# Expert weights of the third phase staged through a bf16 DRAM copy, token loads moved to the Activation queue, and layer-norm statistics scheduled one group later

A Trainium2 kernel in raw Bass for eight cores, reviewed for correctness before it was run.

## The reference

~~~python
import numpy as np
import jax
import jax.numpy as jnp
def _softmax(x, axis=-1):
    return jax.nn.softmax(x, axis=axis)
def _gelu(x):
    return jax.nn.gelu(x, approximate=True)
def _silu(x):
    return jax.nn.silu(x)
def _sigmoid(x):
    return jax.nn.sigmoid(x)
def _layernorm(x, axis=-1, eps=1e-5):
    m = jnp.mean(x, axis=axis, keepdims=True)
    v = jnp.var(x, axis=axis, keepdims=True)
    return (x - m) / jnp.sqrt(v + eps)
def _scatter_add(tgt, idx, src, axis=0):
    return tgt.at[idx].add(src)
def _segment_sum(src, seg, n):
    return jax.ops.segment_sum(src, seg, n)
kernel_name = 'mk_macaron_d1_jaxref_1024_676659'
def setup_inputs(seed: int = 0):
    np.random.seed(seed)
    _w = jnp.asarray
    def _L0_attn_setup():
        import jax, jax.numpy as jnp
        import numpy as np
        D_MODEL = 1024
        N_HEADS = 16
        HEAD_DIM = D_MODEL // N_HEADS
        WINDOW = 64
        HALF = WINDOW // 2
        CHUNK = WINDOW
        B, S = (4, 4096)
        key = jax.random.key(seed)
        ks = jax.random.split(key, 6)
        s = 0.02
        D = D_MODEL
        return {'x': jax.random.normal(ks[0], (B, S, D), jnp.float32), 'Wq': jax.random.normal(ks[1], (D, D), jnp.float32) * s, 'bq': jnp.zeros((D,), jnp.float32), 'Wk': jax.random.normal(ks[2], (D, D), jnp.float32) * s, 'bk': jnp.zeros((D,), jnp.float32), 'Wv': jax.random.normal(ks[3], (D, D), jnp.float32) * s, 'bv': jnp.zeros((D,), jnp.float32), 'Wo': jax.random.normal(ks[4], (D, D), jnp.float32) * s, 'bo': jnp.zeros((D,), jnp.float32)}
    _L0_attn_in = _L0_attn_setup()
    def _L0_ffn_setup():
        import jax, jax.numpy as jnp
        import numpy as np
        B, L, D = (2, 2048, 1024)
        E = 15
        H = D * 1
        K = 3
        T = 1.0
        key = jax.random.key(seed)
        ks = jax.random.split(key, 12)
        s = 0.02
        return {'x': jax.random.normal(ks[0], (B, L, D), dtype=jnp.float32), 'router_W': jax.random.normal(ks[1], (D, E), dtype=jnp.float32) * s, 'router_b': jnp.zeros((E,), dtype=jnp.float32), 'sW1': jax.random.normal(ks[2], (D, H), dtype=jnp.float32) * s, 'sb1': jnp.zeros((H,), dtype=jnp.float32), 'sW2': jax.random.normal(ks[3], (H, D), dtype=jnp.float32) * s, 'sb2': jnp.zeros((D,), dtype=jnp.float32), 'eW1': jax.random.normal(ks[4], (E, D, H), dtype=jnp.float32) * s, 'eb1': jnp.zeros((E, H), dtype=jnp.float32), 'eW2': jax.random.normal(ks[5], (E, H, D), dtype=jnp.float32) * s, 'eb2': jnp.zeros((E, D), dtype=jnp.float32)}
    _L0_ffn_in = _L0_ffn_setup()
    _d = {
        "L0_attn_x": _L0_attn_in["x"],
        "L0_attn_Wq": _L0_attn_in["Wq"],
        "L0_attn_bq": _L0_attn_in["bq"],
        "L0_attn_Wk": _L0_attn_in["Wk"],
        "L0_attn_bk": _L0_attn_in["bk"],
        "L0_attn_Wv": _L0_attn_in["Wv"],
        "L0_attn_bv": _L0_attn_in["bv"],
        "L0_attn_Wo": _L0_attn_in["Wo"],
        "L0_attn_bo": _L0_attn_in["bo"],
        "L0_ffn_router_W": _L0_ffn_in["router_W"],
        "L0_ffn_router_b": _L0_ffn_in["router_b"],
        "L0_ffn_sW1": _L0_ffn_in["sW1"],
        "L0_ffn_sb1": _L0_ffn_in["sb1"],
        "L0_ffn_sW2": _L0_ffn_in["sW2"],
        "L0_ffn_sb2": _L0_ffn_in["sb2"],
        "L0_ffn_eW1": _L0_ffn_in["eW1"],
        "L0_ffn_eb1": _L0_ffn_in["eb1"],
        "L0_ffn_eW2": _L0_ffn_in["eW2"],
        "L0_ffn_eb2": _L0_ffn_in["eb2"],
    }
    _x0 = _d["L0_attn_x"]
    _d["L0_attn_x"] = jax.random.normal(jax.random.fold_in(jax.random.key(seed), 1), (1, 16384, 1024), dtype=_x0.dtype)
    del _x0
    return _d
def reference(L0_attn_x, L0_attn_Wq, L0_attn_bq, L0_attn_Wk, L0_attn_bk, L0_attn_Wv, L0_attn_bv, L0_attn_Wo, L0_attn_bo, L0_ffn_router_W, L0_ffn_router_b, L0_ffn_sW1, L0_ffn_sb1, L0_ffn_sW2, L0_ffn_sb2, L0_ffn_eW1, L0_ffn_eb1, L0_ffn_eW2, L0_ffn_eb2):
    def _L0_attn_ref(x, Wq, bq, Wk, bk, Wv, bv, Wo, bo):
        import jax, jax.numpy as jnp
        import numpy as np
        D_MODEL = 1024
        N_HEADS = 16
        HEAD_DIM = D_MODEL // N_HEADS
        WINDOW = 64
        HALF = WINDOW // 2
        CHUNK = WINDOW
        B, S = (4, 4096)
        b, s, d = x.shape
        h, hd = (N_HEADS, HEAD_DIM)
        scale = 1.0 / np.sqrt(hd).astype(np.float32)
        q = (x @ Wq.T + bq).reshape(b, s, h, hd)
        k = (x @ Wk.T + bk).reshape(b, s, h, hd)
        v = (x @ Wv.T + bv).reshape(b, s, h, hd)
        c = CHUNK
        nb = s // c
        qc = q.reshape(b, nb, c, h, hd)
        pad = jnp.zeros((b, c, h, hd), q.dtype)
        kp = jnp.concatenate([pad, k, pad], axis=1).reshape(b, nb + 2, c, h, hd)
        vp = jnp.concatenate([pad, v, pad], axis=1).reshape(b, nb + 2, c, h, hd)
        k3 = jnp.concatenate([kp[:, :-2], kp[:, 1:-1], kp[:, 2:]], axis=2)
        v3 = jnp.concatenate([vp[:, :-2], vp[:, 1:-1], vp[:, 2:]], axis=2)
        scores = jnp.einsum('bnqhd,bnkhd->bhnqk', qc, k3) * scale
        i = jnp.arange(c)[:, None]
        j = jnp.arange(3 * c)[None, :]
        rel = j - c - i
        band = (rel >= -HALF) & (rel <= HALF)
        n = jnp.arange(nb)[:, None, None]
        keypos = n * c + (j - c)[None, :, :]
        valid = band[None, :, :] & (keypos >= 0) & (keypos < s)
        attn = jax.nn.softmax(jnp.where(valid[None, None], scores, -jnp.inf), axis=-1)
        ctx = jnp.einsum('bhnqk,bnkhd->bnqhd', attn, v3).reshape(b, s, d)
        return ctx @ Wo.T + bo
    def _L0_ffn_ref(x, router_W, router_b, sW1, sb1, sW2, sb2, eW1, eb1, eW2, eb2):
        import jax, jax.numpy as jnp
        import numpy as np
        B, L, D = (2, 2048, 1024)
        E = 15
        H = D * 1
        K = 3
        T = 1.0
        b, l, d = x.shape
        n = b * l
        xt = x.reshape(n, d)
        shared = jax.nn.relu(xt @ sW1 + sb1) @ sW2 + sb2
        logits = xt @ router_W + router_b
        probs = jax.nn.softmax(logits / T, axis=-1)
        top_p, top_i = jax.lax.top_k(probs, K)
        cw = jnp.zeros((n, E), dtype=probs.dtype)
        cw = cw.at[jnp.arange(n)[:, None], top_i].set(top_p)
        h = jax.nn.relu(jnp.einsum('nd,edh->neh', xt, eW1) + eb1)
        ye = jnp.einsum('neh,ehd->ned', h, eW2) + eb2
        routed = jnp.einsum('ned,ne->nd', ye, cw)
        return (shared + routed).reshape(b, l, d)
    x = L0_attn_x
    x = x + 0.5 * _L0_ffn_ref(_layernorm(x, axis=-1), L0_ffn_router_W, L0_ffn_router_b, L0_ffn_sW1, L0_ffn_sb1, L0_ffn_sW2, L0_ffn_sb2, L0_ffn_eW1, L0_ffn_eb1, L0_ffn_eW2, L0_ffn_eb2)
    x = x + _L0_attn_ref(_layernorm(x, axis=-1), L0_attn_Wq, L0_attn_bq, L0_attn_Wk, L0_attn_bk, L0_attn_Wv, L0_attn_bv, L0_attn_Wo, L0_attn_bo)
    x = x + 0.5 * _L0_ffn_ref(_layernorm(x, axis=-1), L0_ffn_router_W, L0_ffn_router_b, L0_ffn_sW1, L0_ffn_sb1, L0_ffn_sW2, L0_ffn_sb2, L0_ffn_eW1, L0_ffn_eb1, L0_ffn_eW2, L0_ffn_eb2)
    return x
~~~

## The kernel before

This version passed the check below.

Parts that the change does not touch are left out, as marked.

~~~python
import numpy as np
from contextlib import ExitStack
import concourse.bass as bass
import concourse.mybir as mybir
from concourse.bass_utils import run_bass_kernel_spmd
F32 = mybir.dt.float32
BF16 = mybir.dt.bfloat16
I32 = mybir.dt.int32
U32 = mybir.dt.uint32
AF = mybir.ActivationFunctionType
ALU = mybir.AluOpType
AX = mybir.AxisListType
P = 128
D = 1024
DC = 8
TOWN = 2048
HALO = 32
TX = TOWN + 2 * HALO
NE = 15
NH = 16
HD = 64
TOPK = 3
EPS = 1e-5
NEG = -1.0e9
NCORE = 8
SEQ = 16384
FAR = 1048576.0
CAP1, CAP3 = 512, 640
NB1, NB3 = NE * CAP1 // P, NE * CAP3 // P
NBX = 80
NRA, NRB, RA_EXP = 5, 3, 1
C_ID, C_UP, C_IO, C_ON = 0, 128, 256, 384
F_IO, F_VAL, F_INV, F_PIX, F_EPS = 0, 15, 32, 49, 50
NCF = 52
class Sig:
    def __init__(self, es, nc, name, book):
        self.h = es.enter_context(nc.semaphore(name))
        self.n = 0
        self.book = book.setdefault(name, {})
    def up(self, key, by=1):
        self.n += by
        self.book[key] = self.n
        return self.h, by
    def at(self, key):
        return self.h, self.book.get(key, 1)
class Mem:
    def __init__(self, nc, base):
# ... lines 48 to 50 left out
    def at(self, off, shape, dt):
        self.k += 1
        return self.nc.alloc_sbuf_tensor_at(f"m{self.k}", shape, dt, offset=off).ap()
    def take(self, shape, dt):
        sz = 1
        for d in shape[1:]:
            sz *= d
        sz *= 2 if dt == BF16 else 4
        o = self.off
        self.off = (o + sz + 31) // 32 * 32
        return self.at(o, shape, dt)
def emit(nc, book):
    x = nc.dram_tensor("x", [TX, D], F32, kind="ExternalInput").ap()
    cbt = nc.dram_tensor("cbt", [P, 512], F32, kind="ExternalInput").ap()
    cft = nc.dram_tensor("cft", [P, NCF], F32, kind="ExternalInput").ap()
    masks = nc.dram_tensor("masks", [P, 3, 192], F32, kind="ExternalInput").ap()
    WqT = nc.dram_tensor("WqT", [D, D], F32, kind="ExternalInput").ap()
    WkT = nc.dram_tensor("WkT", [D, D], F32, kind="ExternalInput").ap()
    WvT = nc.dram_tensor("WvT", [D, D], F32, kind="ExternalInput").ap()
    WoT = nc.dram_tensor("WoT", [D, D], F32, kind="ExternalInput").ap()
    colb = nc.dram_tensor("colb", [P, 24], F32, kind="ExternalInput").ap()
    bv = nc.dram_tensor("bv", [1, D], F32, kind="ExternalInput").ap()
    bo = nc.dram_tensor("bo", [1, D], F32, kind="ExternalInput").ap()
    rW = nc.dram_tensor("rW", [D, NE], F32, kind="ExternalInput").ap()
    rbias = nc.dram_tensor("rbias", [NE], F32, kind="ExternalInput").ap()
    sW1 = nc.dram_tensor("sW1", [D, D], F32, kind="ExternalInput").ap()
    sW2 = nc.dram_tensor("sW2", [D, D], F32, kind="ExternalInput").ap()
    sb2 = nc.dram_tensor("sb2", [1, D], F32, kind="ExternalInput").ap()
    eW1 = nc.dram_tensor("eW1", [NE, D, D], F32, kind="ExternalInput").ap()
    eW2 = nc.dram_tensor("eW2", [NE, D, D], F32, kind="ExternalInput").ap()
    eb1 = nc.dram_tensor("eb1", [P, DC * NE], F32, kind="ExternalInput").ap()
    eb2 = nc.dram_tensor("eb2", [NE, D], F32, kind="ExternalInput").ap()
    out = nc.dram_tensor("out", [TOWN, D], F32, kind="ExternalOutput").ap()
    zd1 = nc.dram_tensor("zd1", [TX + 1, D], BF16).ap()
    zd3 = nc.dram_tensor("zd3", [TOWN + 1, D], BF16).ap()
    Yd1 = nc.dram_tensor("Yd1", [NB1 * P, D], F32).ap()
    Yd3 = nc.dram_tensor("Yd3", [NB3 * P, D], F32).ap()
    es = ExitStack()
    with es:
        def sig(name):
            return Sig(es, nc, name, book)
        A0 = 16512
        mem = Mem(nc, A0)
        R = mem.take([P, 17, D], F32)
        RG = mem.off
        ring = mem.take([P, 4, DC, D], BF16)
        ZT0 = mem.off
        zT = mem.take([P, DC, TX], BF16)
        XB0 = mem.off
        xb = [mem.take([P, D], BF16) for _ in range(4)]
        XT0 = mem.off
        XT = mem.take([P, DC, 512], BF16)
        H0 = mem.off
        H = mem.take([P, DC, 512], BF16)
# ... lines 105 to 129 left out
        ssm = [mem.take([P, 4], F32) for _ in range(2)]
        zTr = mem.take([P, DC, HALO], BF16)
        assert mem.off <= 229344, mem.off
        ident = cb[:, C_ID:C_ID + P]
# ... lines 134 to 164 left out
        tv = rm.take([P, NE], F32)
        mx = rm.take([P, 17, 8], F32)
        mi = rm.take([P, 17, 8], U32)
        assert rm.off <= XT0 + 8192
        bank = [es.enter_context(nc.psum_tensor(f"bk{i}", [P, 512], F32)).ap() for i in range(8)]
        bankh = [b.bitcast(BF16) for b in bank]
        ld = sig("const_loaded")
        ldh = sig("const_loaded_sp")
        ld2 = sig("bias_rows_loaded")
        cs = sig("const_split")
        xs = [sig(f"x_loaded{i}") for i in range(5)]
        wl = [sig(f"w_loaded{i}") for i in range(4)]
        mvr = sig("ln_var_ready")
        sdr = sig("ln_std_ready")
        nrr = sig("ln_scale_ready")
        zr = sig("z_ready")
        zst = [sig(f"z_stored{i}") for i in range(4)]
        tdn = sig("transposed")
        tev = sig("transposed_out")
        lgd = sig("logits_done")
        lga = sig("logits_less_max")
        lge = sig("logits_exp")
        pfx = sig("prefix_ready")
        posd = sig("pos_done")
        posr = sig("pos_read")
# ... lines 190 to 214 left out
        avd = sig("ctx_done")
        avr = sig("ctx_out")
        fld = sig("proj_done")
        fla = sig("proj_out_act")
        flv = sig("proj_out_dve")
        hal = sig("halo_copied")
        units = {}
        last_user = {}
        def new_unit(tag):
            units[tag] = len(units)
        def wslot(tag):
            return ring[:, units[tag] % 4]
        def pe_need_w(pe, tag):
            u = units[tag]
            pe.wait_ge(*wl[u % 4].at(u))
        def issue_w(g, tag, src):
            u = units[tag]
            if u - 4 in last_user:
                s, key = last_user[u - 4]
                g.wait_ge(*s.at(key))
            g.dma_start(ring[:, u % 4], src.rearrange("(c p) n -> p c n", p=P)).then_inc(*wl[u % 4].up(u, 16))
        def ffn(ps, nch, early, cap, zd, Yd, nblk, subs, load_x, first_w, next_w):
            groups = [list(range(4 * q, min(4 * q + 4, nch))) for q in range((nch + 3) // 4)]
            cn = [P if j < 16 else 2 * HALO for j in range(17)]
            def gcols(g):
                w = sum(cn[j] for j in groups[g])
                return 512 * g, w
            sh = (ps, "s")
            ge = early[-1]
            last_user[units[sh + (1,)]] = (m1d, (ps, "s", ge, 7))
            last_user[units[sh + (2,)]] = (m2d, (ps, "s", ge, len(groups[ge]) - 1, 1))
            lastsub = {}
            for i, (r, b0, nb) in enumerate(subs):
                lastsub[r] = i
            for r in range(NE):
                i = lastsub[r]
                last_user[units[(ps, r, 1)]] = (m1d, (ps, i, 7))
                last_user[units[(ps, r, 2)]] = (m2d, (ps, i, subs[i][2] - 1, 1))
            tseq, hseq, yseq = {}, {}, {}
            seq = []
            ng = len(groups)
            pieces = []
            for g in early:
                pieces += [("s1", g, dh) for dh in range(8)]
                pieces += [("s2", g, b, n) for b in range(len(groups[g])) for n in range(2)]
            def piece(turned):
                if pieces and groups[pieces[0][1]][-1] <= turned:
                    seq.append(pieces.pop(0))
            seq.append(("st", 0))
            seq.append(("st", 1))
            seq.append(("z", 0))
            for j in range(nch):
                if j % 4 == 2 and j // 4 + 2 < ng:
                    seq.append(("st", j // 4 + 2))
                if j + 1 < nch:
                    seq.append(("z", j + 1))
                seq.append(("t", j))
                piece(j - 1)
                if j >= 1:
                    seq.append(("lg", j - 1))
            seq.append(("lg", nch - 1))
            for r in range(NRA):
                seq.append(("ra", r))
                piece(nch)
            seq.append(("pos", 0))
            piece(nch)
# ... lines 281 to 292 left out
            seq.append(("gt", 0))
            nsub = len(subs)
            bi = list(range(nch))
            for i in range(nsub):
                seq.append(("m1", i))
                if i + 1 < nsub:
                    seq.append(("gt", i + 1))
                seq.append(("m2", i))
                while bi and len(bi) * nsub > nch * (nsub - 1 - i):
                    seq.append(("bi", bi.pop(0)))
            ts = hs = ys = 0
            for it in seq:
# ... lines 305 to 307 left out
                elif it[0] == "gt":
                    for b in range(subs[it[1]][2]):
                        tseq[("gt", it[1], b)] = ts
                        ts += 1
# ... lines 312 to 337 left out
            IO = iota15.unsqueeze(1).broadcast_to((P, nch, NE))
# ... lines 339 to 345 left out
            def pe_prog(pe):
                for it in seq:
                    k = it[0]
                    if k == "t":
                        j = it[1]
                        n = tseq[it]
                        if j == 0 and load_x:
                            pe.wait_ge(*ld.at("end"))
                        pe.wait_ge(*zr.at((ps, j)))
                        if n >= 2:
# ... lines 356 to 427 left out
                    elif k == "m2":
                        i = it[1]
                        pe.wait_ge(*hr.at((ps, hseq[("m1", i, 7)])))
                        pe_need_w(pe, (ps, subs[i][0], 2))
                        wt = wslot((ps, subs[i][0], 2))
                        for b in range(subs[i][2]):
                            for n in range(2):
                                q = yseq[("m2", i, b, n)]
# ... lines 436 to 442 left out
                    elif k == "gt":
                        i = it[1]
                        for b in range(subs[i][2]):
                            n = tseq[("gt", i, b)]
                            pe.wait_ge(*gx[b].at((ps, i)))
# ... lines 448 to 453 left out
                    elif k == "bi":
# ... lines 455 to 457 left out
                        if n >= 2:
                            pe.wait_ge(*tev.at((ps, n - 2)))
                        pe.transpose(bankh[n % 2][0:16, 0:P], cwb[:, j, :], ident).then_inc(*tdn.up((ps, n)))
                        pe.wait_ge(*tev.at((ps, n)))
                        for h2 in range(2):
                            q = yseq[("bi", j, h2)]
                            if q >= 3:
                                pe.wait_ge(*yev.at((ps, q - 3)))
                            pe.matmul(ybank[q % 3][0:cn[j], :], cwT[:, j % 2, 0:cn[j]],
                                      biasT[0:16, 512 * h2:512 * h2 + 512],
                                      start=True, stop=True).then_inc(*m2d.up((ps, "bi", j, h2)))
            def act_prog(s):
                for it in seq:
                    k = it[0]
                    if k == "st":
                        g = it[1]
                        if g == 0 and load_x:
                            s.wait_ge(*ldh.at("end"))
                        a, b = groups[g][0], groups[g][-1] + 1
                        s.wait_ge(*mvr.at((ps, g)))
                        w = cn[a]
                        s.activation(rstd[0:w, a:b], mv[0:w, a:b, 1], AF.Sqrt,
                                     bias=epsc[0:w, :]).then_inc(*sdr.up((ps, g)))
                    elif k == "z":
                        j = it[1]
                        s.wait_ge(*nrr.at((ps, j // 4)))
                        if j >= 4:
                            s.wait_ge(*tdn.at((ps, tseq[("t", j - 4)])))
                            s.wait_ge(*zst[j % 4].at((ps, j - 4)))
                        w = cn[j]
                        s.activation(xb[j % 4][0:w, :], R[0:w, j, :], AF.Identity, bias=nmr[0:w, j:j + 1],
                                     scale=rstd[0:w, j:j + 1]).then_inc(*zr.up((ps, j)))
                    elif k == "t":
# ... lines 491 to 493 left out
                        pt = bankh[n % 2].rearrange("p (c t) -> p c t", t=P)
                        s.copy(zT[:, :, j * P:j * P + cn[j]], pt[:, :, 0:cn[j]]).then_inc(*tev.up((ps, n)))
                    elif k == "ra" and it[1] == RA_EXP:
                        s.wait_ge(*lga.at(ps))
                        s.activation(flat(ex), flat(ex), AF.Exp)
# ... lines 499 to 506 left out
                    elif k == "m1":
                        i = it[1]
                        w = P * subs[i][2]
                        for dh in range(8):
                            n = hseq[("m1", i, dh)]
                            s.wait_ge(*m1d.at((ps, i, dh)))
                            s.activation(H[:, dh, 0:w], bank[2 + n % 2][:, 0:w], AF.Relu,
                                         bias=eb1c[:, dh, subs[i][0]:subs[i][0] + 1]).then_inc(*hr.up((ps, n)))
                    elif k == "gt":
                        i = it[1]
                        for b in range(subs[i][2]):
                            n = tseq[("gt", i, b)]
                            s.wait_ge(*tdn.at((ps, n)))
# ... lines 520 to 530 left out
            def dve_prog(v):
                def bce(t):
                    return t.unsqueeze(2).broadcast_to((P, nch, NE))
                if load_x:
                    zr0 = Ys[0][0:1, 0:512]
                    v.memset(zr0, 0.0)
                    v.wait_ge(*ldh.at("end"))
                    v.tensor_scalar_mul(bqc, bqc, 0.125)
                    hi, md, lo = (XT[0:2, 2 * q:2 * q + 2, :].rearrange("p a b -> p (a b)") for q in range(3))
# ... lines 540 to 551 left out
                for it in seq:
                    k = it[0]
                    if k == "st":
                        g = it[1]
                        if load_x:
                            v.wait_ge(*xs[g].at("x"))
                        for n, j in enumerate(groups[g]):
                            w = cn[j]
# ... lines 560 to 576 left out
                    elif k == "ra" and it[1] == 0:
                        if load_x:
                            v.wait_ge(*ld2.at("end"))
                        for j in range(nch):
                            v.wait_ge(*lgd.at((ps, j)))
# ... lines 582 to 675 left out
                    elif k == "rb" and it[1] == 2:
                        inv = cf[:, F_INV:F_INV + nch].unsqueeze(1).broadcast_to((P, TOPK, nch))
                        SF, SI = Sf[:, :, 0:nch], Si[:, :, 0:nch]
# ... lines 679 to 691 left out
                    elif k == "ivd":
# ... lines 693 to 695 left out
                        A, B = Ab[j % 2], Bb[j % 2]
# ... lines 697 to 733 left out
                    elif k == "s2":
                        _, g, b, n = it
                        j = groups[g][b]
                        w = cn[j]
                        q = yseq[it]
                        v.wait_ge(*m2d.at((ps, "s", g, b, n)))
# ... lines 740 to 742 left out
                    elif k == "m2":
                        i = it[1]
                        for b in range(subs[i][2]):
                            yb = ybn[(i, b)]
                            if yb >= 2:
# ... lines 748 to 753 left out
                    elif k == "bi":
                        j = it[1]
                        w = cn[j]
                        for n in range(2):
                            q = yseq[("bi", j, n)]
                            v.wait_ge(*m2d.at((ps, "bi", j, n)))
                            dst = R[0:w, j, 512 * n:512 * n + 512]
                            v.tensor_tensor(out=dst, in0=ybank[q % 3][0:w, :], in1=dst,
                                            op=ALU.add).then_inc(*yev.up((ps, q)))
            def sp_prog(sy):
                if load_x:
                    sy.dma_start(Ys[1][0:1, :], bv).then_inc(*ldh.up("bv", 16))
                    sy.dma_start(Ys[1][1:2, :], bo).then_inc(*ldh.up("bo", 16))
                    sy.dma_start(cf, cft).then_inc(*ldh.up("cf", 16))
                    sy.dma_start(colc, colb).then_inc(*ldh.up("colc", 16))
                    sy.dma_start(rbb, rbias.partition_broadcast(P)).then_inc(*ldh.up("rbb", 16))
                    sy.dma_start(eb1c, eb1.rearrange("p (c e) -> p c e", e=NE)).then_inc(*ldh.up("end", 16))
                    for g in range(4):
                        sy.dma_start(R[:, 4 * g:4 * g + 4, :],
                                     x[512 * g:512 * g + 512, :].rearrange("(j p) d -> p j d", p=P)
                                     ).then_inc(*xs[g].up("x", 16))
                    sy.dma_start(R[0:2 * HALO, 16, :], x[TOWN:TX, :]).then_inc(*xs[4].up("x", 16))
                    sy.wait_ge(*cs.at("split"))
                    hz = Ys[0][0:1, 0:512].bitcast(BF16)
                    sy.dma_start(zd1[0:1, :], hz).then_inc(*ld2.up("z1", 16))
                    sy.dma_start(zd3[0:1, :], hz).then_inc(*ld2.up("z3", 16))
                    for row, home in ((0, 64), (1, 32)):
                        for q in range(3):
                            sy.dma_start(biasT[home + q:home + q + 1, :],
                                         XT[row:row + 1, 2 * q:2 * q + 2, :].rearrange("p a b -> p (a b)")
                                         ).then_inc(*ld2.up("end", 16))
                for j in range(nch):
                    sy.wait_ge(*zr.at((ps, j)))
                    sy.dma_start(zd[P * j + 1:P * j + 1 + cn[j], :],
                                 xb[j % 4][0:cn[j], :]).then_inc(*zst[j % 4].up((ps, j), 16))
                for i in range(nsub):
                    b0 = subs[i][1]
                    for b in range(subs[i][2]):
                        yb = ybn[(i, b)]
                        sy.wait_ge(*yev.at((ps, yseq[("m2", i, b, 1)])))
                        sy.dma_start(Yd[P * (b0 + b):P * (b0 + b + 1), :],
                                     Ys[yb % 2]).then_inc(*yst[yb % 2].up((ps, yb), 16))
                for yb in (len(ybn) - 2, len(ybn) - 1):
                    sy.wait_ge(*yst[yb % 2].at((ps, yb)))
            def pool_prog(g):
                def gather(i):
                    r, b0, nb = subs[i]
                    if i == 0:
                        g.wait_ge(*idr.at(ps))
                        for j in range(nch - 4, nch):
                            g.wait_ge(*zst[j % 4].at((ps, j)))
                            g.wait_ge(*tdn.at((ps, tseq[("t", j)])))
                    for b in range(nb):
                        if i > 0:
                            pi = max(q for q in range(i) if subs[q][2] > b)
                            g.wait_ge(*tdn.at((ps, tseq[("gt", pi, b)])))
                        g.indirect_dma_start(xb[b], None, zd, bass.IndirectOffsetOnAxis(
                            ap=idx[:, b0 + b:b0 + b + 1], axis=0)).then_inc(*gx[b].up((ps, i), 16))
                if load_x:
                    g.dma_start(cb, cbt).then_inc(*ld.up("cb", 16))
                    g.dma_start(rWb, rW.rearrange("(c p) e -> p c e", p=P)).then_inc(*ld.up("rW", 16))
                    g.dma_start(maskb, masks).then_inc(*ld.up("mask", 16))
                    g.dma_start(biasT[0:NE, :], eb2).then_inc(*ld.up("eb2", 16))
                    g.dma_start(biasT[NE:NE + 1, :], sb2).then_inc(*ld.up("end", 16))
                for n, (tag, W) in enumerate(first_w):
                    if load_x:
                        g.wait_ge(*xs[(0, 2, 4, 4)[n]].at("x"))
                    issue_w(g, tag, W)
                gather(0)
                issue_w(g, (ps, 1, 1), eW1[1])
                if nsub > 1:
                    gather(1)
                for i in range(nsub):
                    r = subs[i][0]
                    first, last = i == 0 or subs[i - 1][0] != r, lastsub[r] == i
                    if first and r + 1 < NE:
                        issue_w(g, (ps, r + 1, 2), eW2[r + 1])
                    if last and r + 2 < NE:
                        issue_w(g, (ps, r + 2, 1), eW1[r + 2])
                    if i + 2 < nsub:
                        gather(i + 2)
                for tag, W in next_w:
                    issue_w(g, tag, W)
            with nc.Block() as blk:
                blk.tensor(pe_prog)
                blk.scalar(act_prog)
                blk.vector(dve_prog)
                blk.sync(sp_prog)
                blk.gpsimd(pool_prog)
            fv = nc.values_load(flag[0:1, 0:1], min_val=0, max_val=1,
                                skip_runtime_bounds_check_because="a comparison wrote it")
            with nc.If(fv > 0):
                with nc.Block() as blk:
                    @blk.gpsimd
                    def _(g):
                        for e in range(NE):
                            if e:
                                g.wait_ge(*fbm2.at((ps, e - 1, nch - 1, 1)))
                            for m, W in ((2, eW1), (3, eW2)):
                                g.dma_start(ring[:, m], W[e].rearrange("(c p) n -> p c n", p=P)
                                            ).then_inc(*fbw.up((ps, e), 16))
                    @blk.sync
                    def _(sy):
                        sy.nop()
                    @blk.tensor
                    def _(pe):
                        n = q = 0
                        for e in range(NE):
                            pe.wait_ge(*fbw.at((ps, e)))
                            for gi in range(ng):
                                c0, w = gcols(gi)
                                for dh in range(8):
                                    if n >= 2:
                                        pe.wait_ge(*fbh.at((ps, n - 2)))
                                    for c in range(DC):
                                        mm = pe.matmul(bank[2 + n % 2][:, 0:w],
                                                       ring[:, 2, c, dh * P:(dh + 1) * P],
                                                       zT[:, c, c0:c0 + w], start=(c == 0), stop=(c == DC - 1))
                                    mm.then_inc(*fbm1.up((ps, n)))
                                    n += 1
# ... lines 874 to 908 left out
        def attention(first_w, next_w):
# ... lines 910 to 912 left out
            KT = [am.take([P, DC, 256], BF16) for _ in range(3)]
            V = [am.take([P, D], BF16) for _ in range(6)]
# ... lines 915 to 917 left out
            QT = [am.take([P, DC, 256], BF16) for _ in range(2)]
            CT = [am.take([P, DC, 256], BF16) for _ in range(2)]
            assert am.off == YS0
            esc = [am.take([P, 4, 192], BF16) for _ in range(2)]
            PT = [am.take([P, 2, 4, P], BF16) for _ in range(2)]
            assert am.off <= YS0 + 8192
            am.off = H0
            YC, YD = am.take([P, D], F32), am.take([P, D], F32)
            NU = 64
# ... lines 927 to 946 left out
            def comb1(j, q):
                n = gseq.index((j, q))
                seq.append(("ca", (j, q)))
                issue_gathers(min(n + 6, 15) if n < 12 else n + 3)
            def comb(j):
                for q in range(TOPK):
                    comb1(j, q)
            def kitem(g):
                return [("K", g, do) for do in range(8)]
            def qitem(g):
                return [("Q", g, do) for do in range(8)]
            def vitem(b):
                return [("V", b, n) for n in range(2)]
            issue_gathers(5)
            comb(16)
# ... lines 962 to 980 left out
            seq += [("t2", 2), ("t2", 3)]
            comb(5)
            seq.append(("s2a", (4, 5)))
            seq += qitem(0)
            seq += [("s2b", (4, 5)), ("z2", 4), ("z2", 5)]
            comb(6)
            seq += kitem(1)
            comb(7)
            seq.append(("s2a", (6, 7)))
            seq += vitem(2) + vitem(3)
            seq += [("t2", 4), ("t2", 5)]
            seq += [("s2b", (6, 7)), ("z2", 6), ("z2", 7)]
            for s in range(8):
                for i in range(8):
                    u = 8 * s + i
                    fa, fb = [], []
                    if i < 4:
                        if s + 1 < 8:
                            fb += qitem(s + 1)[2 * i:2 * i + 2]
                        b = 2 * s + 4 + i // 2
                        if b <= 15 or (b == 16):
                            fa += vitem(b)[i % 2:i % 2 + 1]
                    else:
                        if s + 2 <= 8:
                            fb += kitem(s + 2)[2 * (i - 4):2 * (i - 4) + 2]
                        if s >= 1:
                            b = 2 * (s - 1) + (i - 4) // 2
                            fa += [("O", b, (i - 4) % 2)]
# ... lines 1009 to 1022 left out
                    if i == 4:
                        if s + 3 < 8:
                            seq += [("t2", 2 * s + 6), ("t2", 2 * s + 7)]
                        elif s + 3 == 8:
                            seq.append(("t8", 0))
                    if i == 5 and s + 4 < 8:
                        seq.append(("s2a", (2 * s + 8, 2 * s + 9)))
                    if i == 6 and s + 4 < 8:
                        seq += [("s2b", (2 * s + 8, 2 * s + 9)), ("z2", 2 * s + 8), ("z2", 2 * s + 9)]
            seq += [("tr", NU - 1), ("av", NU - 2), ("av", NU - 1)]
# ... lines 1033 to 1052 left out
            def fbank(pe, it):
                n = fseq[it]
                if n >= 2:
                    s, key = fev[n - 2]
                    pe.wait_ge(*s.at(key))
                return 6 + n % 2
            def zt_ready(pe, g):
# ... lines 1060 to 1170 left out
            def act_prog(s):
                for it in seq:
# ... lines 1173 to 1189 left out
                    elif k == "t2":
# ... lines 1191 to 1194 left out
                        if j == 16:
                            s.copy(zTr, bk[:, :, HALO:2 * HALO])
                            s.copy(zTg[0][:, :, 0:HALO], bk[:, :, 0:HALO]).then_inc(*fla.up(it))
                        else:
                            o = HALO + P * (j % 2)
# ... lines 1200 to 1208 left out
                    elif k == "t8":
# ... lines 1210 to 1213 left out
                        s.copy(zTg[0][:, :, 0:HALO], zTg[1][:, :, 256:288])
                        s.copy(zTg[0][:, :, HALO:2 * HALO], zTr).then_inc(*hal.up("t8"))
                    elif k == "K":
                        _, g, do = it
# ... lines 1218 to 1259 left out
            def dve_prog(v):
                for it in seq:
# ... lines 1262 to 1283 left out
                    elif k == "s2b":
                        js = it[1]
                        w = P if js[0] < 16 else 64
                        a, b = js[0], js[-1] + 1
                        v.wait_ge(*sdr.at(("a", js)))
# ... lines 1289 to 1299 left out
                    elif k == "V":
                        _, b, n = it
                        w = vw(b)
                        v.wait_ge(*fld.at(it))
                        if b >= 6 and n == 0:
                            v.wait_ge(*avd.at(4 * (b - 6) + 3))
                        v.tensor_copy(V[b % 6][0:w, 512 * n:512 * n + 512],
# ... lines 1307 to 1320 left out
                                                  in_=sbk(u)[half][:, 0:384].rearrange("p (a b) -> p a b", b=192),
                                                  axis=AX.X, op=ALU.max, negate=True)
                        ins.then_inc(*mxr.up(u))
                    elif k == "nm":
                        u = it[1]
                        v.wait_ge(*exr.at(u))
                        v.reciprocal(ssm[u % 2], ssm[u % 2]).then_inc(*rcr.up(u))
            def pool_prog(g):
                for it in seq:
                    k = it[0]
                    if k == "w":
                        issue_w(g, *first_w[it[1]])
                    elif k == "cg":
                        j, q = it[1]
                        w = P if j < 16 else 64
                        bf = buf[(j, q)]
                        p0 = prev_in[(j, q)]
                        if p0 is not None:
                            g.wait_ge(*cmb.at(("a", p0)))
                        if bf == 5 and p0 is None:
                            g.wait_ge(*zr.at(("a", 16)))
                        g.indirect_dma_start(Yg[bf][0:w, :], None, Yd1, bass.IndirectOffsetOnAxis(
                            ap=Sc[0:w, q, j:j + 1], axis=0)).then_inc(*gy[bf].up(("a", (j, q)), 16))
                    elif k == "nm":
                        u = it[1]
                        g.wait_ge(*rcr.at(u))
                        g.tensor_tensor(out=esc[u % 2], in0=esc[u % 2],
                                        in1=ssm[u % 2].unsqueeze(2).broadcast_to((P, 4, 192)),
                                        op=ALU.mult).then_inc(*nrm.up(u))
                for tag, W in next_w:
                    issue_w(g, tag, W)
            with nc.Block() as blk:
                blk.tensor(pe_prog)
# ... lines 1354 to 1356 left out
                @blk.sync
                def _(sy):
                    sy.nop()
        def tail(groups, late):
            fm = Mem(nc, XB0)
# ... lines 1362 to 1366 left out
            for g in late:
                seq.append(("sm1", g))
                seq += [("c", cj.pop(0)) for _ in range(3)]
                seq.append(("sm2", g))
                seq += [("c", cj.pop(0)) for _ in range(1)]
            seq += [("c", j) for j in cj]
            lateset = [j for g in late for j in groups[g]]
# ... lines 1374 to 1451 left out
            def pool_prog(g):
# ... lines 1453 to 1456 left out
                for n in range(4, len(gq)):
                    j, q = gq[n]
                    g.wait_ge(*cmb.at(("t", n - 4)))
                    g.indirect_dma_start(Yg[n % 4], None, Yd3, bass.IndirectOffsetOnAxis(
                        ap=Sc[:, q, j:j + 1], axis=0)).then_inc(*gy[n % 4].up(("t", n), 16))
            def sp_prog(sy):
                for j in done:
                    sy.wait_ge(*cmb.at(("t", gq.index((j, TOPK - 1)))))
                    if j in lateset:
                        sy.wait_ge(*yev.at(("t", ys[(j // 4, j % 4, 1)])))
                    sy.dma_start(out[P * j:P * (j + 1), :], R[:, j, :]).then_inc(*outs.up("end", 16))
                sy.wait_ge(*outs.at("end"))
            with nc.Block() as blk:
                blk.tensor(pe_prog)
# ... lines 1471 to 1478 left out
        def ffn_units(ps):
            for m in (1, 2):
                new_unit((ps, "s", m))
            for r in range(NE):
                for m in (1, 2):
                    new_unit((ps, r, m))
        ffn_units("p1")
        for tag in ("Wk", "Wv", "Wq", "Wo"):
            new_unit(tag)
        ffn_units("p3")
        for m in (1, 2):
            new_unit(("t", "s", m))
        def ffn_first(ps):
            return [((ps, "s", 1), sW1), ((ps, "s", 2), sW2), ((ps, 0, 1), eW1[0]), ((ps, 0, 2), eW2[0])]
        ffn("p1", 17, [0, 1, 2, 3, 4], CAP1, zd1, Yd1, NB1, subs1, True,
            ffn_first("p1"), [("Wk", WkT), ("Wv", WvT)])
        attention([("Wq", WqT), ("Wo", WoT)], ffn_first("p3"))
        groups, _ = ffn("p3", 16, [0, 1], CAP3, zd3, Yd3, NB3, subs3, False,
                        [], [(("t", "s", 1), sW1), (("t", "s", 2), sW2)])
        tail(groups, [2, 3])
def build_program():
    book = {}
    emit(bass.Bass("TRN2", target_bir_lowering=False), book)
    nc = bass.Bass("TRN2", target_bir_lowering=False)
    emit(nc, book)
    return nc
def const_tables(core):
    ar = np.arange(P)
    cbt = np.zeros((P, 512), np.float32)
    cbt[:, C_ID:C_ID + P] = np.eye(P)
    cbt[:, C_UP:C_UP + P] = ar[:, None] < ar[None, :]
# ... lines 1510 to 1513 left out
    val = np.ones((P, 17), np.float32)
    val[2 * HALO:, 16] = 0.0
    if core == 0:
        val[0:HALO, 16] = 0.0
    if core == NCORE - 1:
        val[HALO:2 * HALO, 16] = 0.0
    cft[:, F_VAL:F_VAL + 17] = val
    cft[:, F_INV:F_INV + 17] = (1.0 - val) * FAR
# ... lines 1522 to 1524 left out
    kk = np.arange(192)[None, :]
    band = (kk - q >= 0) & (kk - q <= 2 * HALO)
    first = band & (kk >= HALO) if core == 0 else band
    lastm = band & (kk < P + HALO) if core == NCORE - 1 else band
    mk = np.stack([np.where(b, 0.0, NEG) for b in (first, band, lastm)], axis=1).astype(np.float32)
    return cbt, cft, np.ascontiguousarray(mk)
def prep_inputs(L0_attn_x, L0_attn_Wq, L0_attn_bq, L0_attn_Wk, L0_attn_bk,
                L0_attn_Wv, L0_attn_bv, L0_attn_Wo, L0_attn_bo,
# ... lines 1533 to 1537 left out
    def cols(b):
        return np.asarray(b, f).reshape(DC, P).T
    eb1 = np.asarray(L0_ffn_eb1, f).reshape(NE, DC, P).transpose(2, 1, 0)
    common = {
        "WqT": np.ascontiguousarray(np.asarray(L0_attn_Wq, f).T),
        "WkT": np.ascontiguousarray(np.asarray(L0_attn_Wk, f).T),
        "WvT": np.ascontiguousarray(np.asarray(L0_attn_Wv, f).T),
        "WoT": np.ascontiguousarray(np.asarray(L0_attn_Wo, f).T),
        "colb": np.ascontiguousarray(np.concatenate(
# ... lines 1547 to 1580 left out
~~~

## The change

Each expert's two weight matrices are converted once from float32 to bf16 into the DRAM tensor `wb`. The gpsimd queue does this in idle slots of phase one, of attention and of the start of phase three. Phase three then loads its expert weights from `wb` over the SP queue, at half the bytes, which frees the gpsimd queue for gathers. The token loads are issued from the Activation queue so they start alongside the constants, and each group's statistics are computed shortly before that group is normalised.

~~~diff
--- before.py
+++ after.py
@@ -82,8 +82,9 @@
     eb2 = nc.dram_tensor("eb2", [NE, D], F32, kind="ExternalInput").ap()
     out = nc.dram_tensor("out", [TOWN, D], F32, kind="ExternalOutput").ap()
     zd1 = nc.dram_tensor("zd1", [TX + 1, D], BF16).ap()
     zd3 = nc.dram_tensor("zd3", [TOWN + 1, D], BF16).ap()
+    wb = nc.dram_tensor("wb", [NE, 2, P, DC * D], BF16).ap()
     Yd1 = nc.dram_tensor("Yd1", [NB1 * P, D], F32).ap()
     Yd3 = nc.dram_tensor("Yd3", [NB3 * P, D], F32).ap()
     es = ExitStack()
     with es:
@@ -173,8 +174,10 @@
         ld2 = sig("bias_rows_loaded")
         cs = sig("const_split")
         xs = [sig(f"x_loaded{i}") for i in range(5)]
         wl = [sig(f"w_loaded{i}") for i in range(4)]
+        wh = [sig(f"wb_loaded{i}") for i in range(4)]
+        cvt = [sig(f"wb_written{e}") for e in range(NE)]
         mvr = sig("ln_var_ready")
         sdr = sig("ln_std_ready")
         nrr = sig("ln_scale_ready")
         zr = sig("z_ready")
@@ -223,18 +226,37 @@
         def new_unit(tag):
             units[tag] = len(units)
         def wslot(tag):
             return ring[:, units[tag] % 4]
+        def from_wb(tag):
+            return tag[0] == "p3" and tag[1] != "s"
         def pe_need_w(pe, tag):
             u = units[tag]
-            pe.wait_ge(*wl[u % 4].at(u))
+            if from_wb(tag):
+                pe.wait_ge(*wh[u % 4].at(u))
+            else:
+                pe.wait_ge(*wl[u % 4].at(u))
+        def convert(g, e, m, c0, cn):
+            W = (eW1, eW2)[m]
+            g.dma_start(wb[e, m].rearrange("p (c n) -> p c n", n=D)[:, c0:c0 + cn, :],
+                        W[e].rearrange("(c p) n -> p c n", p=P)[:, c0:c0 + cn, :]
+                        ).then_inc(*cvt[e].up("end", 16))
+        def load_wb(sy, tag):
+            u = units[tag]
+            _, e, m = tag
+            sy.wait_ge(*cvt[e].at("end"))
+            if u - 4 in last_user:
+                s, key = last_user[u - 4]
+                sy.wait_ge(*s.at(key))
+            sy.dma_start(ring[:, u % 4].rearrange("p c n -> p (c n)"), wb[e, m - 1]
+                         ).then_inc(*wh[u % 4].up(u, 16))
         def issue_w(g, tag, src):
             u = units[tag]
             if u - 4 in last_user:
                 s, key = last_user[u - 4]
                 g.wait_ge(*s.at(key))
             g.dma_start(ring[:, u % 4], src.rearrange("(c p) n -> p c n", p=P)).then_inc(*wl[u % 4].up(u, 16))
-        def ffn(ps, nch, early, cap, zd, Yd, nblk, subs, load_x, first_w, next_w):
+        def ffn(ps, nch, early, cap, zd, Yd, nblk, subs, load_x, first_w, converted, next_w):
             groups = [list(range(4 * q, min(4 * q + 4, nch))) for q in range((nch + 3) // 4)]
             cn = [P if j < 16 else 2 * HALO for j in range(17)]
             def gcols(g):
                 w = sum(cn[j] for j in groups[g])
@@ -260,13 +282,12 @@
             def piece(turned):
                 if pieces and groups[pieces[0][1]][-1] <= turned:
                     seq.append(pieces.pop(0))
             seq.append(("st", 0))
-            seq.append(("st", 1))
             seq.append(("z", 0))
             for j in range(nch):
-                if j % 4 == 2 and j // 4 + 2 < ng:
-                    seq.append(("st", j // 4 + 2))
+                if j % 4 == 2 and j // 4 + 1 < ng:
+                    seq.append(("st", j // 4 + 1))
                 if j + 1 < nch:
                     seq.append(("z", j + 1))
                 seq.append(("t", j))
                 piece(j - 1)
@@ -466,8 +487,14 @@
                             pe.matmul(ybank[q % 3][0:cn[j], :], cwT[:, j % 2, 0:cn[j]],
                                       biasT[0:16, 512 * h2:512 * h2 + 512],
                                       start=True, stop=True).then_inc(*m2d.up((ps, "bi", j, h2)))
             def act_prog(s):
+                if load_x:
+                    for g in range(4):
+                        s.dma_start(R[:, 4 * g:4 * g + 4, :],
+                                    x[512 * g:512 * g + 512, :].rearrange("(j p) d -> p j d", p=P)
+                                    ).then_inc(*xs[g].up("x", 16))
+                    s.dma_start(R[0:2 * HALO, 16, :], x[TOWN:TX, :]).then_inc(*xs[4].up("x", 16))
                 for it in seq:
                     k = it[0]
                     if k == "st":
                         g = it[1]
@@ -767,13 +794,8 @@
                     sy.dma_start(cf, cft).then_inc(*ldh.up("cf", 16))
                     sy.dma_start(colc, colb).then_inc(*ldh.up("colc", 16))
                     sy.dma_start(rbb, rbias.partition_broadcast(P)).then_inc(*ldh.up("rbb", 16))
                     sy.dma_start(eb1c, eb1.rearrange("p (c e) -> p c e", e=NE)).then_inc(*ldh.up("end", 16))
-                    for g in range(4):
-                        sy.dma_start(R[:, 4 * g:4 * g + 4, :],
-                                     x[512 * g:512 * g + 512, :].rearrange("(j p) d -> p j d", p=P)
-                                     ).then_inc(*xs[g].up("x", 16))
-                    sy.dma_start(R[0:2 * HALO, 16, :], x[TOWN:TX, :]).then_inc(*xs[4].up("x", 16))
                     sy.wait_ge(*cs.at("split"))
                     hz = Ys[0][0:1, 0:512].bitcast(BF16)
                     sy.dma_start(zd1[0:1, :], hz).then_inc(*ld2.up("z1", 16))
                     sy.dma_start(zd3[0:1, :], hz).then_inc(*ld2.up("z3", 16))
@@ -785,15 +807,22 @@
                 for j in range(nch):
                     sy.wait_ge(*zr.at((ps, j)))
                     sy.dma_start(zd[P * j + 1:P * j + 1 + cn[j], :],
                                  xb[j % 4][0:cn[j], :]).then_inc(*zst[j % 4].up((ps, j), 16))
+                if not load_x:
+                    for r, m in ((0, 1), (0, 2), (1, 1), (1, 2)):
+                        load_wb(sy, (ps, r, m))
                 for i in range(nsub):
-                    b0 = subs[i][1]
+                    r, b0 = subs[i][0:2]
+                    if not load_x and lastsub[r] == i and r + 2 < NE:
+                        load_wb(sy, (ps, r + 2, 1))
                     for b in range(subs[i][2]):
                         yb = ybn[(i, b)]
                         sy.wait_ge(*yev.at((ps, yseq[("m2", i, b, 1)])))
                         sy.dma_start(Yd[P * (b0 + b):P * (b0 + b + 1), :],
                                      Ys[yb % 2]).then_inc(*yst[yb % 2].up((ps, yb), 16))
+                    if not load_x and lastsub[r] == i and r + 2 < NE:
+                        load_wb(sy, (ps, r + 2, 2))
                 for yb in (len(ybn) - 2, len(ybn) - 1):
                     sy.wait_ge(*yst[yb % 2].at((ps, yb)))
             def pool_prog(g):
                 def gather(i):
@@ -818,18 +847,21 @@
                 for n, (tag, W) in enumerate(first_w):
                     if load_x:
                         g.wait_ge(*xs[(0, 2, 4, 4)[n]].at("x"))
                     issue_w(g, tag, W)
+                for e in converted:
+                    for m in range(2):
+                        convert(g, e, m, 0, DC)
                 gather(0)
-                issue_w(g, (ps, 1, 1), eW1[1])
-                if nsub > 1:
-                    gather(1)
+                if load_x:
+                    issue_w(g, (ps, 1, 1), eW1[1])
+                gather(1)
                 for i in range(nsub):
                     r = subs[i][0]
                     first, last = i == 0 or subs[i - 1][0] != r, lastsub[r] == i
-                    if first and r + 1 < NE:
+                    if load_x and first and r + 1 < NE:
                         issue_w(g, (ps, r + 1, 2), eW2[r + 1])
-                    if last and r + 2 < NE:
+                    if load_x and last and r + 2 < NE:
                         issue_w(g, (ps, r + 2, 1), eW1[r + 2])
                     if i + 2 < nsub:
                         gather(i + 2)
                 for tag, W in next_w:
@@ -989,11 +1021,13 @@
             seq.append(("s2a", (6, 7)))
             seq += vitem(2) + vitem(3)
             seq += [("t2", 4), ("t2", 5)]
             seq += [("s2b", (6, 7)), ("z2", 6), ("z2", 7)]
+            cvs = [("cv", e, m, c) for e in range(10) for m in range(2) for c in (0, 2, 4, 6)]
             for s in range(8):
                 for i in range(8):
                     u = 8 * s + i
+                    seq += [cvs.pop(0) for _ in range(1 if s < 4 or i % 2 else 2)]
                     fa, fb = [], []
                     if i < 4:
                         if s + 1 < 8:
                             fb += qitem(s + 1)[2 * i:2 * i + 2]
@@ -1329,8 +1363,10 @@
                 for it in seq:
                     k = it[0]
                     if k == "w":
                         issue_w(g, *first_w[it[1]])
+                    elif k == "cv":
+                        convert(g, it[1], it[2], it[3], 2)
                     elif k == "cg":
                         j, q = it[1]
                         w = P if j < 16 else 64
                         bf = buf[(j, q)]
@@ -1490,12 +1526,12 @@
             new_unit(("t", "s", m))
         def ffn_first(ps):
             return [((ps, "s", 1), sW1), ((ps, "s", 2), sW2), ((ps, 0, 1), eW1[0]), ((ps, 0, 2), eW2[0])]
         ffn("p1", 17, [0, 1, 2, 3, 4], CAP1, zd1, Yd1, NB1, subs1, True,
-            ffn_first("p1"), [("Wk", WkT), ("Wv", WvT)])
-        attention([("Wq", WqT), ("Wo", WoT)], ffn_first("p3"))
+            ffn_first("p1"), [12, 13, 14], [("Wk", WkT), ("Wv", WvT)])
+        attention([("Wq", WqT), ("Wo", WoT)], ffn_first("p3")[0:2])
         groups, _ = ffn("p3", 16, [0, 1], CAP3, zd3, Yd3, NB3, subs3, False,
-                        [], [(("t", "s", 1), sW1), (("t", "s", 2), sW2)])
+                        [], [10, 11], [(("t", "s", 1), sW1), (("t", "s", 2), sW2)])
         tail(groups, [2, 3])
 def build_program():
     book = {}
     emit(bass.Bass("TRN2", target_bir_lowering=False), book)
~~~

## The check

The check is the build for the chip, then a run in the instruction-level simulator with its race detector on. The run must end, and the outputs must be finite and agree with the reference within bounds. The ways it can end:

A. it passes
B. a data race: two accesses to the same memory (SBUF, PSUM or DRAM) that nothing orders, a PSUM bank conflict among them
C. a semaphore race: a wait that different increments can meet, or an increment or clear that is not ordered with a wait and can change what the wait sees
D. deadlock or hang: instructions wait on each other for ever, whether the build finds the cycle, the simulator stops, or the run times out
E. NaN or inf turns up in an output or on the way
F. wrong values: finite, but they differ from the reference by more than the check allows
G. a read of memory that was never written or still holds another tile's data, or an access out of bounds
H. the build refuses the kernel: no space, an operand or instruction that the hardware rules do not allow, or a check of the builder such as low-precision accumulation
I. the chip stops the program with an error

## The review, before the run

**Coverage of `wb`.** Attention converts experts 0–9, with `cvs` holding 10·2·4 = 80 items. The loop pops one per step for `s < 4`, which is 32. For `s >= 4` it pops one on odd `i` and two on even `i`, which is 4·12 = 48. The total is exactly 80, so no `pop` hits an empty list and none is left over. Each (e, m) gets c0 = 0, 2, 4, 6 with two chunks, so all eight are written. Phase one converts 12–14 and phase three 10–11. All 15 experts are filled.

**Semaphore `cvt[e]`.** Several DMAs are in flight on one semaphore, but the only wait is for the final total: 8·16 = 128 for experts 0–9 and 2·16 = 32 for 10–14. No partial set can reach it. The second emission overwrites `book["end"]` with running values. For experts 0–9 and 12–14 every `up` is emitted before phase three. For 10–11, `sp_prog` is emitted before `pool_prog`, so it reads the first pass's 32.

**Ring slots.** Phase three's shared units are 36 and 37, and expert (r, m) is unit 38 + 2r + m − 1.
- Units 38/39 take slots 2/3 after Wq/Wo, across a block boundary and with any `last_user` wait.
- Units 40/41 wait for the shared m1 and m2 of group 1.
- Later loads wait for `m1d` or `m2d` of the last sub-block of expert r. PE had already waited for the earlier fill, so write-after-write is ordered too.
- `wh[u % 4]` has at most one load in flight, and `pe_need_w` picks `wh` exactly where `from_wb` holds.
- Tail units 68/69 still use `wl` and wait on 64/65. The fallback uses slots 2/3, disjoint from them.

**SP order and deadlock.** SP finishes every z store before the first `load_wb`. The shared early pieces it then waits for need PE, ACT and DVE, but no later SP work. In the sub-block loop, the m1 reload waits `m1d(i, 7)`. PE reaches that needing only Y stores of block i − 1, which SP has already issued. The m2 reload follows the stores of block i. Expert r + 1's weights are already resident or requested, so PE does not need the load SP is blocked on. The pool conversions carry no waits, and 10–11 are issued before `gather(0)`.

**Token loads on ACT.** The `xs` semaphores and counts are the same. DVE waits `xs[g]` before reading R, and ACT's z reads R after `nrr`, so the order is transitive. ACT and DVE still wait `ldh` for constants.

**Statistics order.** `st` g + 1 is now placed at j = 4g + 2, ahead of z for 4g + 4. For 17 chunks, group 4 comes at j = 14, before z 16 is emitted at j = 15. DVE now meets some statistics after shared-output pieces. The old order already put groups 3 and 4 after pieces began, and every dependency still points backwards in `seq`.

**Layout and numerics.** `convert` writes p, (c n) and `load_wb` reads p, (c n) into the same [P, 8, 1024] slot. Index m − 1 on load matches `(eW1, eW2)[m]`. The float32-to-bf16 cast happens once, on the gpsimd queue. The Trainium skill's "DMA: Bandwidth & Descriptors" requires that queue for casts. The SP copy is bf16 to bf16.

**Least trusted place.** Attention's conversions `[:, c0:c0 + cn, :]` are unordered DRAM writes interleaved with a 16 KiB row pitch and 4 KiB runs. They are disjoint, but a detector comparing only bounding ranges would flag them. The passing version already had ACT writing `zT[:, :, ...]` beside PE reads of other columns, which argues for exact overlap tests. The omitted attention programs must also ignore `"cv"` items; `seq` already holds items such as `"cg"` and `"w"` that only the pool handles.

Chances: A 83%, B 5%, C 2%, D 3%, E 1%, F 2%, G 1%, H 2%, I 1%.

Forecast: A

## The result

The version passed the check. It also gave the right result on a Trainium2 chip.

## Which parts matter

Each of these was run through the same check:

- the change without its part at lines 470 to 775 (from `for it in seq:`) of the kernel before: passed the check

## Why

Both the changed version and a variant without its part at lines 470 to 775 passed. That part is the move of the token loads to the Activation queue. Loading `R` from either queue therefore satisfies the check, and the same `xs[g]` increments gate the vector engine's reads. No printed run isolates the other places, so what follows rests on the code.

**Filling `wb` before reading it.** `load_wb` starts with `sy.wait_ge(*cvt[e].at("end"))`. Attention issues 10·2·4 = 80 conversions, and its loop pops 4·8 + 4·12 = 80. Each of experts 0–9 gets eight DMAs, so its final count is 128. Experts 10–14 get two, so theirs is 32. Several conversions share one semaphore, but each printed wait is for the full total, which no smaller set of them can reach. For experts 10 and 11, a wait for a running value such as 16 could pass while part of `wb[e]` was unwritten (not run).

The conversions of experts 10 and 11 are emitted after the SP program that waits for them. The program is emitted twice with one `book`, so the second pass finds 32 recorded. A single emission would take the default 1 from `self.book.get(key, 1)` and wait for almost nothing (not run).

**Which load the tensor engine waits for.** `pe_need_w` chooses `wh` where `from_wb(tag)` is true. Had it kept `wl`, no printed code would have recorded a count for a phase-three expert, so the wait would fall back to 1. The slot's earlier loads had already passed that, and the matmul could read old weights (not run).

**Reusing ring slots.** Expert (r, m) of phase three is unit 38 + 2r + m − 1, so expert r + 2 takes the slots of expert r. The waits recorded in `last_user` are for the last matmuls of expert r's last sub-block. The tensor engine reaches them only after the earlier fill. The tail's units 68 and 69 wait on the users of units 64 and 65 in the same way.

**SP order.** The two reloads stand on opposite sides of the Y stores. The first matrix's reload comes before block i's stores and waits for `m1d` of `(ps, i, 7)`. In code order, `m1` of block i follows `m2` of block i − 1, whose stores SP issued on its previous trip.

The second matrix's reload comes after block i's stores, and it waits for the last `m2` of block i. If it came before them, the following could happen. The vector engine drains each result into one of two `Ys` buffers, under `if yb >= 2:`. In a block of four or more tiles, the third tile's drain needs the store of the first. The fourth tile's last matmul reuses the `ybank` bank of the third tile's first half, if `m2` waits on `q - 3` as the printed `bi` code does. In a block of three, the last matmul needs only the second tile's first half drained. SP would stand ahead of that store, waiting for the last matmul of the same block. This would be a deadlock for such block sizes; the sizes in `subs3` are left out (not run).

**Statistics.** `("st", 1)` comes at j = 2, ahead of `("z", 4)`, which is emitted at j = 3. Group 4 comes at j = 14, ahead of `("z", 16)` at j = 15. Two trips later, `z` would stand ahead of its own statistics on the scalar engine. It would then wait on `nrr`, which needs a square root further down the same queue (not run).

**Not settled.** The runs do not show whether the fallback under `nc.If(fv > 0)` was taken, how much time the change saves, or whether the detector's treatment of interleaved DRAM writes is exact in general. Part of the attention and vector code is left out.

## On a chip

The version also gave the right result on a Trainium2 chip, so the usual gap is closed for that run. One point a simulator pass could leave open is the arrival of DMA data: the Trainium skill's "DMA: Bandwidth & Descriptors" says that only the full increment means all data has landed, and the waits on `cvt` and `wh` are for full counts. Other timings and a taken fallback branch are shown by nothing here.

## The review in hindsight

The forecast of a pass was right. What decided it was the counting: 80 conversions against 80 pops, the totals 128 and 32 on `cvt[e]`, and the unit numbers that tie each `wb` load to the earlier user of its slot. The double emission was also checked where it matters for `cvt`, at experts 10 and 11, whose wait is emitted before their conversions.

One argument is weaker than it reads. The review argues that the detector will accept the interleaved writes to `wb` by pointing to engine accesses of `zT`, which is in SBUF. That does not establish how DMA writes to DRAM are compared. The sounder ground is in `convert`: the ranges `c0:c0 + cn` are disjoint, as the review also says, and no reader starts before the total. The pass agrees with that.

On SP order, the review states that the second reload follows the stores without working out when that side is needed. The two `Ys` buffers, with the three banks of `ybank`, give the reason for a block of four tiles.

## What to carry to other kernels

When several DMAs in flight together share one semaphore, check that the only wait on them is for their final total, and count that total from the loops that issue them. When a reload moves to a queue that also stores results, check that the reload's wait comes after each store that the awaited work needs, because the queue issues in order. When a second kind of load fills the same slots, check that each consumer waits on the semaphore of the load that fills its slot, and that no default value can satisfy the wait.
